# A change to a kernel

A Trainium2 kernel in raw Bass. Each change is traced through the code before it is run; then its result is given, and at the end why.

## The inputs

From the reference program:

~~~python
kernel_name = 'mk_adaln_ffn_d2_seqx_r4_50f7b5'
~~~

The reference program's inputs, by name, type and shape:

~~~text
x: float32 [64, 64, 1024]
cond_512: float32 [64, 128]
L0_cond_weights: float32 [4, 64, 64, 3]
L0_cond_biases: float32 [4, 64]
L0_cond_mod_w: float32 [4, 64, 128]
L0_cond_mod_b: float32 [4, 64]
L0_ffn_identity: float32 [1024, 1024]
L1_cond_weights: float32 [4, 64, 64, 3]
L1_cond_biases: float32 [4, 64]
L1_cond_mod_w: float32 [4, 64, 128]
L1_cond_mod_b: float32 [4, 64]
L1_ffn_W_base: float32 [1024, 1024]
L1_ffn_b_base: float32 [1024]
L1_ffn_lora_A: float32 [16, 8, 1024]
L1_ffn_lora_B: float32 [16, 1024, 8]
L1_ffn_router_W: float32 [16, 1024]
L1_ffn_router_b: float32 [16]
L1_ffn_domain_prior: float32 [16]
L1_ffn_active: int32 [4]
~~~

## The kernel

This version passes the check below. Parts that the changes do not touch are left out, as marked.

~~~python
from contextlib import ExitStack
import concourse.bass as bass
import numpy as np
from concourse import mybir
ALU = mybir.AluOpType
ACT = mybir.ActivationFunctionType
F32 = mybir.dt.float32
F32R = mybir.dt.float32r
I32 = mybir.dt.int32
AX_X = mybir.AxisListType.X
NB, C, L = 64, 64, 1024
P = 128
NPAIR = NB // 2
HL = L // 2
STYLE = 128
NL, K = 4, 3
PAD = 2
NSH = 2 * PAD + 1
MINI = 8
MH = MINI // 2
CHUNKS = L // P
# ... lines 22 to 24 left out
E_TOT, E_ACT, R = 16, 4, 8
ZR = E_ACT * R
NZ = ZR + E_ACT
LORA_SCALE = 16.0 / 8.0
PRIOR_EPS = 1e-12
# ... lines 30 to 36 stand in the diff
def ffn_outs(pairs):
    return 2 * pairs + 2
def stores(pairs):
    return 16 * pairs + 16
def build(nc, a):
    with ExitStack() as ctx:
        def sb(name, shape, dt=F32):
            return ctx.enter_context(nc.sbuf_tensor(name, shape, dt))
        def sem(name):
            return ctx.enter_context(nc.semaphore(name))
        bank = [ctx.enter_context(nc.psum_tensor(f"bank{i}", [P, 512], F32)) for i in range(8)]
        comp_ps, conv_ps, ffn_ps, lora_ps = bank[0:2], bank[2:4], bank[4:6], bank[6]
        x1 = nc.dram_tensor("x1_dram", [NB, C, L], F32, kind="Internal").ap()
        modb = sb("modb", [P, NL])
        bias = sb("bias", [P, NL])
# ... lines 52 to 68 left out
        m1, m2, m3, m4 = mst[:, 0:3], mst[:, 3:7], mst[:, 7:10], mst[:, 10:14]
        pst = sb("pst", [P, 2, 2, C])
# ... lines 71 to 76 left out
        z16, u16 = (w[:, :].rearrange("p (e b m) -> p e b m", e=2, b=NB) for w in win)
# ... lines 78 to 92 left out
        w3_h = [sb(f"w3_h{h}", [P, 2 * P], F32R) for h in range(2)]
        w3_l = [sb(f"w3_l{h}", [P, 2 * P], F32R) for h in range(2)]
# ... lines 95 to 98 left out
        conv = [conv_buf[:, h, :] for h in range(2)]
# ... lines 100 to 122 left out
        z_sum = sb("z_sum", [2 * NZ, P])
# ... lines 124 to 134 left out
        layers = [
# ... lines 136 to 145 left out
        for n, ly in enumerate(layers):
# ... lines 147 to 150 left out
        zs = {k: sem(k) for k in (
            "style_acc pack_ready lora_in ident_made iota_made bias_row_moved ln_in ln_ready sel_ready bt_acc bt_ready ar_acc "
            "lora_late ar_ready bb_acc bb_ready z_acc logit_ready exp_ready zcat_ready zt_acc zt_ready zeroed sta_zero fold_made z_out fold_acc").split()}
        block = ctx.enter_context(nc.Block())
        @block.sync
        def _(sp):
            def load_params(ly):
                s = ly["s"]
                for g in range(2):
                    sp.dma_start(w_in[half(g)], ly["w"].rearrange("l o i k -> o l i k")).then_inc(s["w_load"], 16)
                for g in range(2):
                    if ly["lora"]:
                        sp.dma_start(mw_in[half(g)], ly["mw"].rearrange("l c s -> c l s")).then_inc(s["mw_load"], 16)
                    sp.dma_start(modb[half(g)], ly["mb"].rearrange("l c -> c l"), allow_slow_non_contiguous=True).then_inc(s["params"], 16)
                    sp.dma_start(bias[half(g)], ly["b"].rearrange("l c -> c l"), allow_slow_non_contiguous=True).then_inc(s["params"], 16)
            def load_lora():
                for dst, src in ((act_i[:, :], a["L1_ffn_active"].unsqueeze(0).broadcast_to([P, E_ACT])),
# ... lines 168 to 171 left out
                    sp.dma_start(dst, src).then_inc(zs["lora_in"], 16)
# ... lines 173 to 176 left out
            def load_f(ly, ec):
                sp.dma_start(f_rows[ec % 4][:, :], ly["f"][ec * P:(ec + 1) * P, :]).then_inc(ly["s"][f"f_load{ec % 4}"], 16)
            def load_x(ly, j):
                x_pair = ly["x"].rearrange("(j h) c l -> j c h l", h=2)
                sp.dma_start(xraw[half(0)], x_pair[j]).then_inc(ly["s"]["x_load"], 16)
                sp.dma_start(xraw[half(1), :, 0:L - 1], x_pair[j, :, :, 1:L]).then_inc(ly["s"]["x_load"], 16)
            def rows(t):
                return t.rearrange("(j h) c l -> j (h c) l", h=2)
            def load_res(ly, j):
                sp.dma_start(xres[:, :], rows(ly["x"])[j]).then_inc(ly["s"]["res_load"], 16)
            def store(ly, j):
                sp.dma_start(rows(ly["out"])[j], xout[:, :]).then_inc(ly["s"]["stored"], 16)
            first, second = layers
            load_params(first)
            for n, ly in enumerate(layers):
                s = ly["s"]
                sp.sem_inc(s["stored"], 16)
                if n:
                    sp.wait_ge(first["s"]["stored"], stores(NPAIR))
                    load_ends(ly, EARLY, NPAIR)
                    load_f(ly, 3)
                else:
                    load_ends(ly, 0, NPAIR)
# ... lines 200 to 211 stand in the diff
                    sp.wait_ge(s["edge_ready"], 1)
                    load_params(second)
                    load_lora()
                with sp.Fori(2, NPAIR) as j:
                    sp.wait_ge(s["x_ready"], 2 * j)
                    load_x(ly, j)
                    sp.wait_ge(s["ffn_out"], ffn_outs(j - 1))
                    store(ly, j - 2)
                    load_res(ly, j - 1)
                if not n:
                    sp.wait_ge(s["stored"], stores(EARLY))
                    load_ends(second, 0, EARLY)
                sp.wait_ge(s["ffn_out"], ffn_outs(NPAIR - 1))
                store(ly, NPAIR - 2)
                load_res(ly, NPAIR - 1)
                if not n:
                    sp.wait_ge(s["x_ready"], 2 * NPAIR)
                    sp.wait_ge(s["stored"], stores(1))
                    load_x(second, 0)
                    sp.wait_ge(zs["bb_ready"], 1)
                    for ec in range(2):
                        load_f(second, ec)
                sp.wait_ge(s["ffn_out"], ffn_outs(NPAIR))
# ... lines 235 to 237 left out
            sp.wait_ge(s["stored"], stores(NPAIR))
        @block.gpsimd
        def _(pool):
# ... lines 241 to 253 left out
            for g in range(2):
                pool.wait_ge(zs["fold_made"], g + 1)
                nc.gpsimd.affine_select(out=fold[:, :], in_=fold[:, :], compare_op=ALU.not_equal, fill=1.0, base=-NZ * g,
                                        pattern=[[-1, NZ]], channel_multiplier=1).then_inc(zs["fold_made"], 1)
            for ly in layers:
# ... lines 259 to 264 left out
                def put_edge(j, h):
                    dst = conv[h][:, :]
                    dst = bass.AP(dst.tensor, dst.offset, [list(dst.ap[0]), [HL - 2, 2], [1, 2]])
                    nc.gpsimd.tensor_copy(dst, edge[:, bass.ds(2 * j + h, 1), :, :].rearrange("p b g m -> p (b g) m")
                                          ).then_inc(s["c_edge"], 1)
                def body(j, first=False):
# ... lines 271 to 280 left out
                for i, (at, hi, lo) in enumerate(((9, dmv_h, dmv_l), (0, qst_h, qst_l), (4, tst_h, tst_l))):
                    pool.wait_ge(s["split_hi"], i + 1)
                    nc.gpsimd.tensor_tensor(lo[:, :, :], sta[:, at:at + hi.shape[1]].rearrange("p a q c -> p a (q c)"),
                                            hi[:, :, :].bitcast(F32), ALU.subtract).then_inc(s["split_ready"], 1)
# ... lines 285 to 288 left out
        def _(act):
# ... lines 290 to 319 left out
            def prep(i):
                ly = layers[1]
                if i == 1:
                    prep_late_loads(ly)
                    prep_wt(ly, 0)
                elif i == 2:
                    prep_wt(ly, 1)
                    prep_sqrt(ly)
                elif i == 4:
# ... lines 329 to 334 stand in the diff
                if n == 0:
                    nc.scalar.dma_start(style_in, a["cond_512"]).then_inc(s["style_load"], 16)
                    for g in range(2):
# ... lines 338 to 341 left out
                    prep_mst(ly)
                def fw_high(g0, g1):
                    for g in range(g0, g1):
# ... lines 345 to 353 stand in the diff
                        act.wait_ge(s["conv_acc"], 2 * j)
# ... lines 355 to 401 stand in the diff
                        for h in range(2):
                            if part:
                                act.wait_ge(s["ct_ready"], 4 * j + h + 1)
                            else:
                                act.wait_ge(s["ct_acc"], 2 * j + h + 1)
                            nc.scalar.copy(ct_h[:, ks, h, :],
                                           conv_ps[h][:, :].rearrange("p (k o) -> p k o", o=C)[:, ks, :]).then_inc(s["ct_hi"], 1)
                def gate_exp(j):
                    act.wait_ge(zs["logit_ready"], j + 1)
                    nc.scalar.activation(gate[:, 8:12], gate[:, 4:8], ACT.Exp).then_inc(zs["exp_ready"], 1)
# ... lines 412 to 435 stand in the diff
                    gate_exp(NPAIR - 1)
                    zt_out(NPAIR - 1)
        @block.vector
        def _(dve):
            v = nc.vector
            stt = v.scalar_tensor_tensor
            steps_done = [0, 0]
            def linker(n):
                def link(ins):
                    steps_done[n] += 1
                    ins.then_inc(layers[n]["s"]["chain"], 1)
                    dve.wait_ge(layers[n]["s"]["chain"], steps_done[n])
                return link
# ... lines 449 to 458 left out
            def prep_turned(ly, link):
# ... lines 460 to 464 left out
                v.tensor_copy(mw_t, bank[6][:, :].rearrange("p (l c) -> p l c", l=NL)).then_inc(s["modt"], 1)
                dve.wait_ge(s["w2_acc"], 1)
                v.tensor_copy(wsum_t[:, :, :], bank[7][0:C, :].rearrange("p (l o) -> p l o", l=NL)).then_inc(s["modt"], 1)
            def prep_styles(ly, link):
# ... lines 469 to 473 left out
                v.tensor_tensor(ssq[:, :, :], s_all[:, :, :], s_all[:, :, :], ALU.mult).then_inc(s["s_ready"], 1)
            def prep_scales(ly, link):
                s = ly["s"]
                s_all, lam1, lam2, lam3, lam4, beta = (ly[k] for k in SCALES)
                dve.wait_ge(s["d_acc"], 1)
                v.tensor_scalar(dvar[:, :, :], bank[6][:, 0:NL * NB].rearrange("p (l b) -> p l b", l=NL),
                                SCALE * SCALE, EPS, ALU.mult, ALU.add).then_inc(s["dvar_ready"], 1)
# ... lines 481 to 525 left out
            def prep_split(ly, link):
                for p in range(2):
                    v.tensor_copy(pst[half(p), 1 - p, :, :], wk[half(p), 2, p:p + 2, 0, :])
                    last = v.tensor_copy(pst[half(p), p, 1 - p, :], wk[half(p), 2, 2 * p, 0, :])
                link(last)
                for at, hi in ((9, dmv_h), (0, qst_h), (4, tst_h)):
                    v.tensor_copy(hi[:, :, :], sta[:, at:at + hi.shape[1]].rearrange("p a q c -> p a (q c)")
                                  ).then_inc(ly["s"]["split_hi"], 1)
            def prep_bias(ly, link, i):
                s = ly["s"]
                dve.wait_ge(s["bias_acc"], i + 1)
                lam, add, dst = ((ly["lam2"][:, :], add2[:, :], bc[0]), (ly["lam3"][:, 0:NB], add3[:, :], bc[1]),
                                 (ly["lam4"][:, :], bias[:, 3:4].broadcast_to([P, NB]), ly["beta"]))[i]
                link(v.tensor_tensor(bc[2][:, :], bank[6][:, 0:NB], lam, ALU.mult))
                v.tensor_tensor(dst[:, :], bc[2][:, :], add, ALU.add).then_inc(s["bias_ready"], 1)
# ... lines 541 to 559 left out
            def prep_b_turned(g):
                dve.wait_ge(zs["bt_acc"], g + 1)
                v.tensor_copy(b_t[:, :].rearrange("e (p g) -> e g p", g=CHUNKS)[:, 4 * g:4 * g + 4, :],
                              bank[7][:, :].rearrange("e (g p) -> e g p", g=4)).then_inc(zs["bt_ready"], 1)
# ... lines 564 to 567 left out
            def prep_rows(link):
# ... lines 569 to 572 left out
                v.tensor_copy(const4[:, :], bank[6][:, 256:256 + E_ACT]).then_inc(zs["ar_ready"], 1)
            def prep_b_rows(link):
                dve.wait_ge(zs["bb_acc"], 1)
                for g in range(2):
                    cols = slice(512 * g, 512 * g + 512)
                    v.tensor_copy(bb[0:64, cols], bank[6 + g][0:64, :])
                    link(v.tensor_copy(b_part[64:96, cols].bitcast(F32R), bank[6 + g][64:96, :]))
                    v.tensor_tensor(bb[64:96, cols], bank[6 + g][64:96, :], b_part[64:96, cols], ALU.subtract)
# ... lines 581 to 586 stand in the diff
                    prep_squares(ly, link)
                elif i == 1:
                    prep_turned(ly, link)
                    prep_styles(ly, link)
                elif i == 2:
                    prep_scales(ly, link)
                elif i == 3:
# ... lines 594 to 597 left out
                elif i == 5:
                    prep_bias(ly, link, 0)
                    prep_b_turned(0)
                    prep_bias(ly, link, 1)
                    prep_b_turned(1)
                    prep_prior(link)
                elif i == 6:
# ... lines 605 to 610 stand in the diff
                if not e:
                    dve.wait_ge(s["res_load"], 16 * j + 16)
# ... lines 613 to 615 left out
            for n, ly in enumerate(layers):
                s = ly["s"]
                s_all, lam1, lam2, lam3, lam4, beta = (ly[k] for k in SCALES)
# ... lines 619 to 634 left out
                def fw_low(g0, g1):
                    for g in range(g0, g1):
                        dve.wait_ge(s["fw_hi"], g + 1)
                        at = (slice(None), slice(4 * (g % 2), 4 * (g % 2) + 4), slice((g // 2) * P, (g // 2 + 1) * P))
                        v.tensor_tensor(fw_l[at], bank[6 + g % 2][:, :].rearrange("p (k e) -> p k e", k=4), fw_h[at].bitcast(F32),
                                        ALU.subtract).then_inc(s["fw_ready"], 1)
                def scaled(dst, ps, lam, add, shape, tmp):
                    link(v.tensor_tensor(tmp, ps, lam.broadcast_to(shape), ALU.mult))
                    return v.tensor_tensor(dst, tmp, add.broadcast_to(shape), ALU.add)
                tm = mtmp[:, :]
                def ends_0():
# ... lines 646 to 657 left out
                def ends_1():
                    dve.wait_ge(s["m1_acc"], 1)
                    both = lambda t: t[:, :].unsqueeze(1).unsqueeze(3)
                    scaled(y8[:, :, :, 1:1 + MH], bank[4][:, :].rearrange("p (e b m) -> p e b m", e=2, m=MH), both(lam1), both(add1),
                           [P, 2, NB, MH], tm.rearrange("p (e b m) -> p e b m", e=2, m=MH)).then_inc(s["y8_ready"], 1)
                    link(v.memset(z16[:, :, :, 0::2 * MH + 1], 0.0))
                def ends_2():
# ... lines 665 to 671 stand in the diff
                                    ALU.subtract).then_inc(s["z16_ready"], 1)
                    link(v.memset(u16[:, :, :, 0::2 * MH + 1], 0.0))
# ... lines 674 to 680 stand in the diff
                            link(last)
                    last.then_inc(s["u16_ready"], 1)
# ... lines 683 to 720 stand in the diff
                            s_all[:, 0, bass.ds(2 * j + h, 1)], tw[h][:, 0, :, 0, :]).then_inc(s["t_lo"], 1)
                        dve.wait_ge(s["t_lo"], 2 * j + h + 1)
# ... lines 723 to 728 stand in the diff
                        dve.wait_ge(s["ct_hi"], 4 * j + 2 * part + h + 1)
                        v.tensor_tensor(ct_l[:, ks, h, :], conv_ps[h][:, :].rearrange("p (k o) -> p k o", o=C)[:, ks, :],
                                        ct_h[:, ks, h, :].bitcast(F32), ALU.subtract).then_inc(s["ct_ready"], 1)
                GSTEPS = 7
                def gates(j):
# ... lines 734 to 739 left out
                    v.tensor_scalar(gate[:, 4:8], gate[:, 0:4], gate[:, 12:13], None, ALU.subtract).then_inc(zs["logit_ready"], 1)
# ... lines 741 to 743 left out
                    glink(v.tensor_scalar(gate[:, 0:4], gate[:, 8:12], gate[:, 14:15], LORA_SCALE, ALU.mult, ALU.mult), 5)
                    glink(v.tensor_tensor(za[:, :].rearrange("p (e r) -> p e r", r=R),
                                          lora_ps[:, P:P + ZR].rearrange("p (e r) -> p e r", r=R),
                                          gate[:, 0:4].unsqueeze(2).broadcast_to([P, E_ACT, R]), ALU.mult), 6)
# ... lines 748 to 767 stand in the diff
                ends_4()
# ... lines 769 to 791 stand in the diff
                        ffn_result(ly, NPAIR - 1, e)
        @block.tensor
        def _(pe):
            mm = nc.tensor.matmul
            def three(out, wh, wl, xh, xl, start, stop):
                mm(out, wh, xh, start=start, stop=False, skip_group_check=True)
                mm(out, wh, xl, start=False, stop=False, skip_group_check=True)
                return mm(out, wl, xh, start=False, stop=stop, skip_group_check=True)
            flat = lambda t: t.rearrange("p q c -> p (q c)")
# ... lines 801 to 833 left out
            def prep_bias(ly, i):
                s = ly["s"]
                if i:
                    pe.wait_ge(s["bias_ready"], i)
                else:
                    pe.wait_ge(s["mst_ready"], 1)
                steps = (((1, 3), m2, add1), (range(3), m3, bc[0]), (range(4), m4, bc[1]))[i]
                for k in steps[0]:
                    last = mm(bank[6][:, 0:NB], flat(steps[1][:, k, :, :]), steps[2][:, :], start=(k == steps[0][0]),
                              stop=(k == steps[0][-1]))
                last.then_inc(s["bias_acc"], 1)
# ... lines 845 to 891 left out
            def ffn_chunk(ly, j, k, es=(0, 1)):
                for e in es:
                    cols = slice(512 * e, 512 * e + 512)
                    last = three(ffn_ps[e][:, :], ctf(ct_h, k), ctf(ct_l, k), fw_h[:, k, cols], fw_l[:, k, cols],
                                 k == 0, k == CHUNKS - 1 and not ly["lora"])
                return last
            def ffn_begin(ly, j):
                s = ly["s"]
                pe.wait_ge(s["ct_ready"], 4 * j + 2)
                if ly["lora"]:
                    pe.wait_ge(s["ct_ready"], 4 * j + 4)
                    for k in range(CHUNKS):
                        for part in (ct_h, ct_l):
                            last = mm(lora_ps[0:2 * NZ, 0:P], ar[:, k, :], ctf(part, k), start=(k == 0 and part is ct_h),
                                      stop=(k == CHUNKS - 1 and part is ct_l), skip_group_check=True)
                    last.then_inc(zs["z_acc"], 1)
                pe.wait_ge(s["ffn_out"], ffn_outs(j))
# ... lines 909 to 920 left out
            for n, ly in enumerate(layers):
                s = ly["s"]
                if n == 0:
                    pe.wait_ge(zs["ident_made"], 2)
                    pe.wait_ge(s["style_load"], 16)
                    nc.tensor.transpose(bank[5][:, 0:NB], style_in, ident[0:NB, 0:NB]).then_inc(zs["style_acc"], 1)
# ... lines 927 to 929 left out
                def turn_weights(g0, g1):
                    for g in range(g0, g1):
                        ec = g // 2
                        pe.wait_ge(s[f"f_load{ec % 4}"], 16 * (ec // 4 + 1))
# ... lines 934 to 944 left out
                def ends_1():
                    pe.wait_ge(s["x8_ready"], 1)
                    pe.wait_ge(s["mst_ready"], 1)
                    if n:
                        pe.wait_ge(layers[0]["s"]["ffn_out"], ffn_outs(NPAIR))
                    for sh in range(3):
                        last = mm(bank[4][:, :], flat(m1[:, sh, :, :]), x8[:, :, :, sh:sh + MH].rearrange("p e b m -> p (e b) m"),
                                  start=(sh == 0), stop=(sh == 2))
# ... lines 953 to 974 stand in the diff
                                      start=(e == 0 and i == 0), stop=(i == 3), skip_group_check=True)
                    last.then_inc(s["m4_acc"], 1)
                flat2 = lambda t, g: t[:, 2 * g:2 * g + 2, :].rearrange("p b n -> p (b n)")
                def stage_p(j):
                    for h in range(2):
                        pe.wait_ge(s["w3_ready"], 2 * j + h + 1)
                        for g in range(2):
                            last = three(comp_ps[h][:, g * C:(g + 4) * C], w3_h[h][:, g * P:(g + 1) * P],
                                         w3_l[h][:, g * P:(g + 1) * P], flat2(dmv_h, g), flat2(dmv_l, g), g == 0, g == 1)
                        last.then_inc(s["p_acc"], 1)
                def stage_q(j):
                    pe.wait_ge(s["p_ready"], 2 * j + 2)
                    out = comp_ps[0][:, :].rearrange("p (h r c) -> p h r c", h=2, c=C)
                    for i, (t, rs) in enumerate(Q_STEPS):
                        a0, cnt = 2 * rs[0] - t + 2, len(rs)
                        src = slice(a0, a0 + 2 * cnt - 1, 2)
                        last = three(out[:, :, rs[0] + 2:rs[0] + 2 + cnt, :], qst_h[:, 1 - t, :], qst_l[:, 1 - t, :],
                                     p_h[:, :, src, :], p_l[:, :, src, :], i == 0, i == 3)
                    last.then_inc(s["q_acc"], 1)
                def stage_t(j):
                    for h in range(2):
                        pe.wait_ge(s["q_ready"], 2 * j + h + 1)
                        for i, (d, rs) in enumerate(T_STEPS):
                            u0, cnt = (d + 2 * rs[0]) // 2 + 2, len(rs)
                            src = slice((rs[0] + 2) * C, (rs[0] + 2 + cnt) * C)
                            last = three(comp_ps[1 - h][:, u0 * C:(u0 + cnt) * C], tst_h[:, d + 2, :], tst_l[:, d + 2, :],
                                         q_h[:, h, src], q_l[:, h, src], i == 0, i == len(T_STEPS) - 1)
                        last.then_inc(s["t_acc"], 1)
                def stage_conv(j, h, first=False):
                    pe.wait_ge(s["t_ready"], 2 * j + h + 1)
                    pe.wait_ge(s["x_ready"], 2 * j + h + 1)
                    if not first:
                        pe.wait_ge(s["ct_ready"], 4 * j)
                    for u in range(NSH):
                        last = three(conv_ps[h][:, :], flat(tw[h][:, 0, u, :, :]), flat(tw[h][:, 1, u, :, :]),
                                     x_h[h][:, u:u + HL], x_l[h][:, u:u + HL], u == 0, u == NSH - 1)
                    last.then_inc(s["conv_acc"], 1)
                def stage_turn(j):
                    for h in range(2):
                        pe.wait_ge(s["c_mid"], 2 * j + h + 1)
# ... lines 1015 to 1018 left out
                def fold_z(j):
                    if ly["lora"]:
                        pe.wait_ge(zs["z_out"], j + 1)
                        mm(lora_ps[:, P:P + NZ], z_sum[:, :], fold[:, :], start=True, stop=True).then_inc(zs["fold_acc"], 1)
                def turn_z(j):
                    if ly["lora"]:
                        pe.wait_ge(zs["zcat_ready"], j + 1)
                        nc.tensor.transpose(lora_ps[:, 256:256 + P], zcat[:, :], ident[:, :]).then_inc(zs["zt_acc"], 1)
# ... lines 1027 to 1069 stand in the diff
                ends_4()
                turn_weights(14, 16)
# ... lines 1072 to 1088 stand in the diff
                    stage_conv(j, 0)
                    if step is not None:
                        prep_between(step)
                    stage_conv(j, 1)
                    ffn_chunk(ly, j - 1, 5)
                    stage_turn(j)
# ... lines 1095 to 1106 stand in the diff
                    fold_z(NPAIR - 1)
                    for k in range(CHUNKS - 2):
                        ffn_chunk(ly, NPAIR - 1, k)
                    turn_z(NPAIR - 1)
                    ffn_end(ly, NPAIR - 1)
# ... lines 1112 to 1128 left out
~~~

## The check

Each version is built for the chip and then run in the instruction-level simulator with its race detector on. The run must end, and the outputs must be finite and agree with the reference within bounds. A version can fail by a data race, a semaphore race, a deadlock, NaN or inf, wrong values, a read of memory that it has not written, or a refusal by the build. The simulator fills memory that was never written with NaN and refuses most reads of bytes that still belong to an earlier tile.

## Change 1, to the kernel above

~~~diff
--- before.py
+++ after.py
@@ -30,7 +30,7 @@
 Q_STEPS = [(t, [r for r in range(-2, 2) if -2 <= 2 * r - t <= 2 and not (t == -2 and r == 1)]) for t in (0, -2, -1, 1)]
 T_STEPS = [(0, [-2, -1, 0, 1]), (2, [-2, -1, 0, 1]), (-2, [-1, 0, 1])]
 SCALES = ("s_all", "lam1", "lam2", "lam3", "lam4", "beta")
-PREP, PREPS = 3, 7
+PREP, PREPS = 2, 7
 EARLY = NPAIR - 4
 def half(p):
     return slice(C * p, C * p + C)
@@ -200,12 +200,11 @@
                     for ec in range(4):
                         load_f(ly, ec)
                     load_x(ly, 0)
+                sp.wait_ge(s["x_ready"], 2)
+                load_x(ly, 1)
                 for ec in range(4, CHUNKS):
                     sp.wait_ge(s["fw_acc"], 2 * (ec - 3))
                     load_f(ly, ec)
-                    if ec == 4:
-                        sp.wait_ge(s["x_ready"], 2)
-                        load_x(ly, 1)
                 sp.wait_ge(s["fw_acc"], 2 * CHUNKS)
                 load_res(ly, 0)
                 if not n:
@@ -329,6 +328,13 @@
                     prep_mst(ly)
                 elif i == 5:
                     prep_prior()
+                elif i == PREPS:
+                    act.wait_ge(ly["s"]["split_hi"], 1)
+                    w3_high(ly, 0)
+            def w3_high(ly, j):
+                for h in range(2):
+                    nc.scalar.activation(w3_h[h][:, :], pst[:, :, :, :].rearrange("p a q c -> p (a q c)"), ACT.Copy,
+                                         scale=ly["lam3"][:, bass.ds(2 * j + h, 1)]).then_inc(ly["s"]["w3_hi"], 1)
             for n, ly in enumerate(layers):
                 s = ly["s"]
                 s_all, lam1, lam2, lam3, lam4, beta = (ly[k] for k in SCALES)
@@ -345,9 +351,6 @@
                         act.wait_ge(s["fw_acc"], g + 1)
                         dst = fw_h[:, 4 * (g % 2):4 * (g % 2) + 4, (g // 2) * P:(g // 2 + 1) * P]
                         nc.scalar.copy(dst, bank[6 + g % 2][:, :].rearrange("p (k e) -> p k e", k=4)).then_inc(s["fw_hi"], 1)
-                def w3_high(j, h):
-                    nc.scalar.activation(w3_h[h][:, :], pst[:, :, :, :].rearrange("p a q c -> p (a q c)"), ACT.Copy,
-                                         scale=lam3[:, bass.ds(2 * j + h, 1)]).then_inc(s["w3_hi"], 1)
                 def x_high(j, first=False):
                     act.wait_ge(s["x_load"], 32 * j + 32)
                     if not first:
@@ -355,47 +358,40 @@
                     for h in range(2):
                         nc.scalar.copy(x_h[h][:, PAD:PAD + HL],
                                        xraw[:, h, :].rearrange("p (m q) -> p m q", q=2)[:, :, 0]).then_inc(s["x_hi"], 1)
-                def compose_high(j, first=False, lora=False):
+                def p_high(j):
                     for h in range(2):
                         act.wait_ge(s["p_acc"], 2 * j + h + 1)
                         nc.scalar.activation(p_h[:, h, :, :].rearrange("p a c -> p (a c)"), comp_ps[h][:, 0:5 * C], ACT.Copy,
                                              scale=lam2[:, bass.ds(2 * j + h, 1)]).then_inc(s["p_hi"], 1)
-                    if first and n == 0:
-                        fw_high(0, 2)
-                    if lora:
-                        act.wait_ge(zs["z_acc"], j)
-                        nc.scalar.copy(z_sum[:, :], lora_ps[0:2 * NZ, 0:P]).then_inc(zs["z_out"], 1)
+                def q_high(j):
                     act.wait_ge(s["q_acc"], j + 1)
                     for h in range(2):
                         nc.scalar.activation(q_h[:, h, :], comp_ps[0][:, 4 * C * h:4 * C * (h + 1)], ACT.Copy,
                                              scale=lam1[:, bass.ds(2 * j + h, 1)]).then_inc(s["q_hi"], 1)
-                    if first and n == 0:
-                        fw_high(2, 4)
-                    if lora:
-                        gate_exp(j - 1)
-                    for h in range(2):
-                        w3_high(j + 1, h)
-                    x_high(j, first)
+                def t_high(j):
                     for h in range(2):
                         act.wait_ge(s["t_acc"], 2 * j + h + 1)
                         nc.scalar.activation(tw[h][:, 0, :, 0, :], comp_ps[1 - h][:, 0:NSH * C].rearrange("p (u c) -> p u c", c=C),
                                              ACT.Copy, scale=s_all[:, 0, bass.ds(2 * j + h, 1)]).then_inc(s["t_hi"], 1)
+                def compose_high(j, lora=False):
+                    p_high(j)
+                    if lora:
+                        act.wait_ge(zs["z_acc"], j)
+                        nc.scalar.copy(z_sum[:, :], lora_ps[0:2 * NZ, 0:P]).then_inc(zs["z_out"], 1)
+                    q_high(j)
+                    if lora:
+                        gate_exp(j - 1)
+                    w3_high(ly, j + 1)
+                    x_high(j)
+                    t_high(j)
                     if lora:
                         zt_out(j - 1)
-                def conv_out(j, first=False, step=None):
-                    if first and not n:
-                        fw_high(4, 6)
-                    for h in range(2):
-                        if first and h:
-                            fw_high(6 * (1 - n), 2 + 6 * (1 - n))
-                        act.wait_ge(s["conv_acc"], 2 * j + h + 1)
-                        nc.scalar.activation(conv[h][:, 2:HL - 2], conv_ps[h][:, 2:HL - 2], ACT.Identity,
-                                             scale=lam4[:, bass.ds(2 * j + h, 1)],
-                                             bias=beta[:, bass.ds(2 * j + h, 1)]).then_inc(s["c_mid"], 1)
-                        if not h and step is not None:
-                            prep(step)
-                    if first:
-                        fw_high(2 + 6 * (1 - n), 2 * CHUNKS)
+                def conv_scaled(j, h):
+                    act.wait_ge(s["conv_acc"], 2 * j + h + 1)
+                    nc.scalar.activation(conv[h][:, 2:HL - 2], conv_ps[h][:, 2:HL - 2], ACT.Identity,
+                                         scale=lam4[:, bass.ds(2 * j + h, 1)],
+                                         bias=beta[:, bass.ds(2 * j + h, 1)]).then_inc(s["c_mid"], 1)
+                def turned_high(j, first=False):
                     for part, ks in enumerate((slice(0, 6), slice(6, 8))):
                         if part and not first:
                             act.wait_ge(s["ffn_acc"], 2 * j)
@@ -412,24 +408,64 @@
                 def zt_out(j):
                     act.wait_ge(zs["zt_acc"], j + 1)
                     nc.scalar.copy(zt[0:98, :], lora_ps[0:98, 256:256 + P]).then_inc(zs["zt_ready"], 1)
-                act.wait_ge(s["split_hi"], 1)
-                for h in range(2):
-                    w3_high(0, h)
-                compose_high(0, True)
+                if n == 0:
+                    act.wait_ge(s["split_hi"], 1)
+                    w3_high(ly, 0)
+                p_high(0)
+                if n == 0:
+                    fw_high(0, 2)
+                q_high(0)
+                if n == 0:
+                    fw_high(2, 4)
+                w3_high(ly, 1)
+                x_high(0, True)
+                t_high(0)
                 act.wait_ge(s["bias_ready"], 3)
-                conv_out(0, True)
-                if n == 0:
-                    with act.Fori(1, PREP) as j:
-                        compose_high(j)
-                        conv_out(j)
+                if n == 0:
+                    p_high(1)
+                    fw_high(4, 6)
+                    conv_scaled(0, 0)
+                    q_high(1)
+                    fw_high(6, 8)
+                    conv_scaled(0, 1)
+                else:
+                    conv_scaled(0, 0)
+                    fw_high(0, 2)
+                    p_high(1)
+                    conv_scaled(0, 1)
+                    fw_high(2, 4)
+                    q_high(1)
+                    fw_high(4, 8)
+                w3_high(ly, 2)
+                x_high(1)
+                t_high(1)
+                fw_high(8, 2 * CHUNKS)
+                turned_high(0, True)
+                def body(j, step=None, composed=False):
+                    if not composed:
+                        compose_high(j, ly["lora"])
+                    elif ly["lora"]:
+                        act.wait_ge(zs["z_acc"], j)
+                        nc.scalar.copy(z_sum[:, :], lora_ps[0:2 * NZ, 0:P]).then_inc(zs["z_out"], 1)
+                        gate_exp(j - 1)
+                        zt_out(j - 1)
+                    conv_scaled(j, 0)
+                    if step is not None:
+                        prep(step)
+                    conv_scaled(j, 1)
+                    turned_high(j)
+                body(1, None, True)
+                if n == 0:
                     for step in range(PREPS):
-                        compose_high(PREP + step)
-                        conv_out(PREP + step, False, step)
+                        body(PREP + step, step)
                     act.wait_ge(zs["bb_ready"], 1)
                     nc.scalar.dma_start(bb[97:98, :].bitcast(F32), b_part[96:97, :]).then_inc(zs["bias_row_moved"], 16)
-                with act.Fori(1 if n else PREP + PREPS, NPAIR) as j:
-                    compose_high(j, False, ly["lora"])
-                    conv_out(j)
+                    with act.Fori(PREP + PREPS, NPAIR - 1) as j:
+                        body(j)
+                    body(NPAIR - 1, PREPS)
+                else:
+                    with act.Fori(2, NPAIR) as j:
+                        body(j)
                 if ly["lora"]:
                     act.wait_ge(zs["z_acc"], NPAIR)
                     nc.scalar.copy(z_sum[:, :], lora_ps[0:2 * NZ, 0:P]).then_inc(zs["z_out"], 1)
@@ -581,6 +617,13 @@
                 dve.wait_ge(zs["lora_late"], 32)
                 link(v.tensor_copy(bb[96:97, :], bias_in))
                 v.tensor_tensor(b_part[96:97, :], bias_in, bb[96:97, :].bitcast(F32), ALU.subtract).then_inc(zs["bb_ready"], 1)
+            def low(dst, ps, lam, high):
+                return stt(out=dst, in0=ps, scalar=lam, in1=high.bitcast(F32), op0=ALU.mult, op1=ALU.subtract)
+            def w3_low(ly, j):
+                for h in range(2):
+                    dve.wait_ge(ly["s"]["w3_hi"], 2 * j + h + 1)
+                    low(w3_l[h][:, :], pst[:, :, :, :].rearrange("p a q c -> p (a q c)"), ly["lam3"][:, bass.ds(2 * j + h, 1)],
+                        w3_h[h][:, :]).then_inc(ly["s"]["w3_ready"], 1)
             def prep(i):
                 ly, link = layers[1], linker(1)
                 if i == 0:
@@ -605,6 +648,9 @@
                     prep_bias(ly, link, 2)
                     prep_rows(link)
                     prep_b_rows(link)
+                elif i == PREPS:
+                    prep_split(ly, link)
+                    w3_low(ly, 0)
             def ffn_result(ly, j, e):
                 s = ly["s"]
                 dve.wait_ge(s["ffn_acc"], 2 * j + e + 1)
@@ -665,7 +711,7 @@
                     dve.wait_ge(s["m2_acc"], 1)
                     both = lambda t: t[:, :].unsqueeze(1).unsqueeze(3)
                     for q in range(2):
-                        link(scaled(z16[:, :, :, 1 + q:1 + 2 * MH:2], bank[q][:, :].rearrange("p (e b m) -> p e b m", e=2, m=MH),
+                        link(scaled(z16[:, :, :, 1 + q:1 + 2 * MH:2], bank[4 + q][:, :].rearrange("p (e b m) -> p e b m", e=2, m=MH),
                                     both(lam2), both(add2), [P, 2, NB, MH], tm.rearrange("p (e b m) -> p e b m", e=2, m=MH)))
                     v.tensor_tensor(z16[half(0), 0, :, 1], z16[half(0), 0, :, 1], add2q[half(0), :], ALU.subtract)
                     v.tensor_tensor(z16[half(1), 1, :, 2 * MH], z16[half(1), 1, :, 2 * MH], add2q[half(1), :],
@@ -674,7 +720,7 @@
                 def ends_3():
                     dve.wait_ge(s["m3_acc"], 1)
                     for e in range(2):
-                        last = scaled(u16[:, e, :, 1:1 + 2 * MH], bank[4 + e][:, :].rearrange("p (b m) -> p b m", m=2 * MH),
+                        last = scaled(u16[:, e, :, 1:1 + 2 * MH], bank[2 + e][:, :].rearrange("p (b m) -> p b m", m=2 * MH),
                                       lam3[:, 0:NB].unsqueeze(2), add3[:, :].unsqueeze(2), [P, NB, 2 * MH],
                                       tm.rearrange("p (b m) -> p b m", m=2 * MH))
                         if e == 0:
@@ -683,38 +729,21 @@
                 def ends_4():
                     dve.wait_ge(s["m4_acc"], 1)
                     link(v.tensor_tensor(tm[:, 0:256].rearrange("p (b m) -> p b m", m=4),
-                                         bank[0][:, 0:256].rearrange("p (b m) -> p b m", m=4),
+                                         bank[4][:, 0:256].rearrange("p (b m) -> p b m", m=4),
                                          lam4[:, :].unsqueeze(2).broadcast_to([P, NB, 4]), ALU.mult))
                     v.tensor_scalar(edge[:, :, :, :].rearrange("p b g m -> p (b g m)"), tm[:, 0:256], bias[:, 3:4], None,
                                     ALU.add).then_inc(s["edge_ready"], 1)
-                def low(dst, ps, lam, high):
-                    return stt(out=dst, in0=ps, scalar=lam, in1=high.bitcast(F32), op0=ALU.mult, op1=ALU.subtract)
-                def w3_low(j, h):
-                    dve.wait_ge(s["w3_hi"], 2 * j + h + 1)
-                    low(w3_l[h][:, :], pst[:, :, :, :].rearrange("p a q c -> p (a q c)"), lam3[:, bass.ds(2 * j + h, 1)],
-                        w3_h[h][:, :]).then_inc(s["w3_ready"], 1)
-                def compose_low(j, lora=False, first=False):
+                def p_low(j):
                     for h in range(2):
                         dve.wait_ge(s["p_hi"], 2 * j + h + 1)
                         low(p_l[:, h, :, :].rearrange("p a c -> p (a c)"), comp_ps[h][:, 0:5 * C], lam2[:, bass.ds(2 * j + h, 1)],
                             p_h[:, h, :, :].rearrange("p a c -> p (a c)")).then_inc(s["p_ready"], 1)
-                    if first:
-                        if ly is layers[0]:
-                            for i in range(3):
-                                prep_bias(ly, link, i)
-                            fw_low(0, 2)
+                def q_low(j):
                     dve.wait_ge(s["q_hi"], 2 * j + 2)
                     for h in range(2):
                         low(q_l[:, h, :], comp_ps[0][:, 4 * C * h:4 * C * (h + 1)], lam1[:, bass.ds(2 * j + h, 1)],
                             q_h[:, h, :]).then_inc(s["q_ready"], 1)
-                    if first and n == 0:
-                        fw_low(2, 4)
-                    if lora:
-                        gates(j - 1)
-                    for h in range(2):
-                        w3_low(j + 1, h)
-                    if first and n == 0:
-                        ends_0()
+                def t_low(j):
                     for h in range(2):
                         dve.wait_ge(s["t_hi"], 2 * j + h + 1)
                         low(tw[h][:, 1, :, 0, :], comp_ps[1 - h][:, 0:NSH * C].rearrange("p (u c) -> p u c", c=C),
@@ -723,6 +752,13 @@
                         v.tensor_copy(tw[h][half(1), :, :, 1, :], tw[h][half(0), :, :, 0, :].bitcast(F32))
                         v.tensor_copy(tw[h][half(0), :, 1:NSH, 1, :], tw[h][half(1), :, 0:NSH - 1, 0, :].bitcast(F32)
                                       ).then_inc(s["t_ready"], 1)
+                def compose_low(j, lora=False):
+                    p_low(j)
+                    q_low(j)
+                    if lora:
+                        gates(j - 1)
+                    w3_low(ly, j + 1)
+                    t_low(j)
                 def turned_low(j, part):
                     ks = (slice(0, 6), slice(6, 8))[part]
                     for h in range(2):
@@ -748,20 +784,42 @@
                     v.tensor_copy(zcat[:, 2 * ZR:3 * ZR].bitcast(F32R), za[:, :])
                     glink(v.tensor_copy(zcat[:, 0:ZR].bitcast(F32R), za[:, :]), 7)
                     v.tensor_tensor(zcat[:, ZR:2 * ZR], za[:, :], zcat[:, 0:ZR], ALU.subtract).then_inc(zs["zcat_ready"], 1)
-                for h in range(2):
-                    w3_low(0, h)
-                compose_low(0, first=True)
-                if n:
+                if n == 0:
+                    w3_low(ly, 0)
+                    p_low(0)
+                    for i in range(3):
+                        prep_bias(ly, link, i)
+                    fw_low(0, 2)
+                    q_low(0)
+                    fw_low(2, 4)
+                    w3_low(ly, 1)
+                    ends_0()
+                    t_low(0)
+                    p_low(1)
+                    ends_1()
+                    fw_low(4, 6)
+                    q_low(1)
+                    fw_low(6, 8)
+                    ends_2()
+                    w3_low(ly, 2)
+                else:
+                    p_low(0)
+                    q_low(0)
+                    w3_low(ly, 1)
+                    t_low(0)
                     for e in range(2):
                         ffn_result(layers[0], NPAIR - 1, e)
-                    fw_low(0, 6)
+                    fw_low(0, 2)
+                    p_low(1)
+                    fw_low(2, 4)
+                    q_low(1)
+                    fw_low(4, 6)
+                    w3_low(ly, 2)
                     ends_0()
                     ends_1()
-                else:
-                    ends_1()
-                    fw_low(4, 6)
-                fw_low(6, 8)
-                ends_2()
+                    fw_low(6, 8)
+                    ends_2()
+                t_low(1)
                 fw_low(8, 12)
                 ends_3()
                 fw_low(12, 14)
@@ -769,23 +827,27 @@
                 fw_low(14, 16)
                 for part in range(2):
                     turned_low(0, part)
-                def body(j, step=None):
-                    compose_low(j, ly["lora"])
+                def body(j, step=None, composed=False):
+                    if not composed:
+                        compose_low(j, ly["lora"])
+                    elif ly["lora"]:
+                        gates(j - 1)
                     if step is not None:
                         prep(step)
                     turned_low(j, 0)
                     ffn_result(ly, j - 1, 0)
                     ffn_result(ly, j - 1, 1)
                     turned_low(j, 1)
-                if n == 0:
-                    with dve.Fori(1, PREP) as j:
-                        body(j)
+                body(1, None, True)
+                if n == 0:
                     for step in range(PREPS):
                         body(PREP + step, step)
-                with dve.Fori(1 if n else PREP + PREPS, NPAIR) as j:
-                    body(j)
-                if n == 0:
-                    prep_split(layers[1], linker(1))
+                    with dve.Fori(PREP + PREPS, NPAIR - 1) as j:
+                        body(j)
+                    body(NPAIR - 1, PREPS)
+                else:
+                    with dve.Fori(2, NPAIR) as j:
+                        body(j)
                 if n:
                     gates(NPAIR - 1)
                     for e in range(2):
@@ -953,22 +1015,22 @@
                     last.then_inc(s["m1_acc"], 1)
                 def ends_2():
                     pe.wait_ge(s["y8_ready"], 1)
-                    pe.wait_ge(s["t_ready"], 2)
                     for i, (q, sh) in enumerate(((1, 1), (0, 0), (1, 0), (0, -1))):
-                        last = mm(bank[q][:, :], flat(m2[:, i, :, :]),
+                        last = mm(bank[4 + q][:, :], flat(m2[:, i, :, :]),
                                   y8[:, :, :, 1 + sh:1 + sh + MH].rearrange("p e b m -> p (e b) m"),
                                   start=(i < 2), stop=(i >= 2))
                     last.then_inc(s["m2_acc"], 1)
                 def ends_3():
                     pe.wait_ge(s["z16_ready"], 1)
+                    pe.wait_ge(s["c_mid"], 2)
                     for e in range(2):
                         for sh in range(3):
-                            last = mm(bank[4 + e][:, :], flat(m3[:, sh, :, :]), z16[:, e, :, sh:sh + 2 * MH],
+                            last = mm(bank[2 + e][:, :], flat(m3[:, sh, :, :]), z16[:, e, :, sh:sh + 2 * MH],
                                       start=(sh == 0), stop=(sh == 2))
                     last.then_inc(s["m3_acc"], 1)
                 def ends_4():
                     pe.wait_ge(s["u16_ready"], 1)
-                    out4 = bank[0][:, 0:4 * NB].rearrange("p (b e m) -> p b e m", e=2, m=2)
+                    out4 = bank[4][:, 0:4 * NB].rearrange("p (b e m) -> p b e m", e=2, m=2)
                     for e in range(2):
                         for i in range(4):
                             last = mm(out4[:, :, e, :], flat(m4[:, i, :, :]), u16[:, e, :, MH * e + i:MH * e + i + 3:2],
@@ -1027,43 +1089,51 @@
                 if ly["lora"]:
                     pe.wait_ge(zs["bias_row_moved"], 16)
                     pe.wait_ge(zs["fold_made"], 3)
-                if n:
-                    ffn_begin(layers[0], NPAIR - 1)
-                    ffn_chunk(layers[0], NPAIR - 1, 0)
                 pe.wait_ge(s["split_ready"], 1)
                 stage_p(0)
-                if n:
-                    ffn_chunk(layers[0], NPAIR - 1, 1)
-                else:
+                if n == 0:
                     for i in range(3):
                         prep_bias(ly, i)
                     turn_weights(0, 2)
+                else:
+                    ffn_begin(layers[0], NPAIR - 1)
+                    for k in (0, 1):
+                        ffn_chunk(layers[0], NPAIR - 1, k)
                 pe.wait_ge(s["split_ready"], 2)
                 stage_q(0)
-                if n:
+                if n == 0:
+                    turn_weights(2, 4)
+                else:
                     for k in (2, 3):
                         ffn_chunk(layers[0], NPAIR - 1, k)
-                else:
-                    turn_weights(2, 4)
                 pe.wait_ge(s["split_ready"], 3)
                 stage_t(0)
-                if n:
+                if n == 0:
+                    pe.wait_ge(s["t_ready"], 2)
+                    stage_p(1)
+                    ends_1()
+                    turn_weights(4, 6)
+                    stage_conv(0, 0, True)
+                    stage_q(1)
+                    turn_weights(6, 8)
+                    ends_2()
+                    stage_conv(0, 1, True)
+                else:
                     for k in (4, 5):
                         ffn_chunk(layers[0], NPAIR - 1, k)
                     ffn_end(layers[0], NPAIR - 1)
                     stage_conv(0, 0, True)
                     turn_weights(0, 2)
+                    pe.wait_ge(s["t_ready"], 2)
+                    stage_p(1)
                     stage_conv(0, 1, True)
-                    turn_weights(2, 6)
+                    turn_weights(2, 4)
+                    stage_q(1)
+                    turn_weights(4, 6)
                     ends_1()
-                else:
-                    ends_1()
-                    turn_weights(4, 6)
-                    stage_conv(0, 0, True)
-                turn_weights(6, 8)
-                ends_2()
-                if not n:
-                    stage_conv(0, 1, True)
+                    turn_weights(6, 8)
+                    ends_2()
+                stage_t(1)
                 turn_weights(8, 12)
                 ends_3()
                 turn_weights(12, 14)
@@ -1072,17 +1142,20 @@
                 pe.wait_ge(s["fw_ready"], 2 * CHUNKS)
                 stage_turn(0)
                 pe.wait_ge(s["edge_ready"], 1)
-                def body(j, step=None):
-                    stage_p(j)
+                def body(j, step=None, composed=False):
+                    if not composed:
+                        stage_p(j)
                     ffn_begin(ly, j - 1)
                     ffn_chunk(ly, j - 1, 0)
                     if not ly["lora"]:
                         ffn_chunk(ly, j - 1, 1, (0,))
-                    stage_q(j)
+                    if not composed:
+                        stage_q(j)
                     fold_z(j - 1)
                     ffn_chunk(ly, j - 1, 1, (0, 1) if ly["lora"] else (1,))
                     ffn_chunk(ly, j - 1, 2)
-                    stage_t(j)
+                    if not composed:
+                        stage_t(j)
                     for k in (3, 4):
                         ffn_chunk(ly, j - 1, k)
                     turn_z(j - 1)
@@ -1095,12 +1168,11 @@
                     ffn_end(ly, j - 1)
                     if step is not None:
                         prep_after(step)
-                if n == 0:
-                    with pe.Fori(1, PREP) as j:
-                        body(j)
+                body(1, None, True)
+                if n == 0:
                     for step in range(PREPS):
                         body(PREP + step, step)
-                with pe.Fori(1 if n else PREP + PREPS, NPAIR) as j:
+                with pe.Fori(2 if n else PREP + PREPS, NPAIR) as j:
                     body(j)
                 if n:
                     ffn_begin(ly, NPAIR - 1)
~~~

### Trace

1. Hunks in diff order.
 - `PREP` goes 3→2; the prep steps run in pairs 2 to 8.
 - SP: `load_x(ly, 1)` moves ahead of the `load_f` loop (xraw, x_ready, x_load).
 - ACT: `prep(PREPS)` runs layer 1's `w3_high(ly, 0)` (pst, w3_h, w3_hi). `compose_high` splits into p/q/t parts, and the start is reordered so that pair 1 is composed early.
 - DVE: `low` and `w3_low` move out; `prep(PREPS)` does `prep_split` and `w3_low(ly, 0)`. `ends_2` reads banks 4,5; `ends_3` banks 2,3; `ends_4` bank 4. The start is reordered per layer.
 - PE: the ends matmuls use the same new banks, with a `c_mid` wait in `ends_3`; the start is reordered; `body` gains `composed`.

2. Trip counts. Layer 0: the start composes pairs 0 and 1; `body(1, None, True)`; steps 0..6 give pairs 2..8; ACT and DVE run `Fori(9, 31)` plus `body(31, 7)`, and PE runs `Fori(9, 32)`. Each covers 1..31. Layer 1 runs body(1), then 2..31. The counts agree.

3. Does layer 1's early `prep_split` overwrite dmv_h, qst_h, tst_h or pst while layer 0 uses them? It follows `compose_low(31)`, whose `t_low(31)` waits `t_hi` ≥ 64. ACT raises that after `t_acc` 64, so PE has finished p, q and t of pair 31. ACT's last layer 0 read of pst is `w3_high(ly, 32)`, and `w3_low(ly, 32)` waits `w3_hi` 66. ACT's new write of w3_h waits `split_hi` ≥ 1, which follows that DVE read in program order, with a `link` wait between. Closed by those waits and, for DVE's own read of pst in `w3_low(ly, 32)`, by the `t_lo` wait in `t_low(31)`.

4. Banks. `ends_2` writes banks 4,5 after `y8_ready`, which comes after DVE read bank 4 in `ends_1`. In layer 1 the earlier `ffn_out` wait for `ffn_outs(NPAIR)` on PE covers layer 0's use of both banks. `ends_3` writes conv banks 2,3 after `c_mid` ≥ 2, so ACT has read both conv results. `ends_4` reuses bank 4 after `u16_ready`, later than z16. `stage_p(1)` waits `t_ready` 2 before overwriting comp banks. The Trainium skill calls for guarding PSUM by bank, and these waits do so. Bank 5's old style use has its reader among left-out lines; DVE's later y8 work rests on the styles.

5. Does `t_high(1)` overwrite tw while `conv(0)` reads it? PE issues `stage_t(1)` after both `stage_conv(0, h)` in each layer; the Trainium skill states that matmuls complete in program order, so `t_acc` 3 follows. `x_high(1)` waits `conv_acc` 2. Closed.

6. Layer 0 start, as a dependency walk. PE: p(1), ends_1, turn 4-5, conv(0,0), q(1), turn 6-7, ends_2, conv(0,1), t(1). DVE: ends_0, t_low(0), p_low(1), ends_1, fw_low 4-5, q_low(1), fw_low 6-7, ends_2, `w3_low(ly, 2)`, t_low(1). ACT: p_high(1), fw_high 4-5, conv_scaled(0,0), q_high(1), fw_high 6-7, conv_scaled(0,1), `w3_high(ly, 2)`, x_high(1). Here DVE runs `ends_0` and `ends_1` before it asks for pair 2's w3, so PE passes ends_1 and turn 6-7, and ACT reaches `w3_high(ly, 2)`. SP's early wait on `x_ready` 2 needs only f chunks 0 and 1, loaded before. No cycle.

7. Layer 1 start, the same walk. ACT after `conv_scaled(0, 1)`: `fw_high(2, 4)`, `q_high(1)`, `fw_high(4, 8)`, then `w3_high(ly, 2)`. DVE: `q_low(1)`, `fw_low(4, 6)`, `w3_low(ly, 2)`, `ends_0()`, `ends_1()`, `fw_low(6, 8)`. PE: `stage_q(1)`, `turn_weights(4, 6)`, `ends_1()`, `turn_weights(6, 8)`, `ends_2()`.

8. Can DVE pass `w3_low(ly, 2)`? It waits `w3_hi` ≥ 2*2 + 0 + 1 = 5. Layer 1's `w3_hi` has 2 from `prep(PREPS)` and 2 from `w3_high(ly, 1)`: 4. The fifth comes from `w3_high(ly, 2)`, behind `fw_high(4, 8)` in ACT's stream. That loop has g = 4, 5, 6, 7 and executes `act.wait_ge(s["fw_acc"], g + 1)`; g = 6 needs `fw_acc` 7.

9. `fw_acc` 7 belongs to g = 6 of `turn_weights(6, 8)`, which PE issues only after `ends_1()`. PE's `ends_1` starts with `pe.wait_ge(s["x8_ready"], 1)`. The natural producer is DVE's `ends_0`, which prepares the x8 that this first ends stage reads; its body is left out. On DVE, `ends_0()` stands after `w3_low(ly, 2)`. The increment itself is not printed, but the printed sequence fits: `ends_1` on DVE raises `y8_ready` for PE's `ends_2`, and `ends_2` raises `z16_ready` for `ends_3`.

10. So there is a closed loop: DVE at `w3_low(ly, 2)` waits for ACT's fifth `w3_hi`; ACT at g = 6 waits for PE's `fw_acc` 7; PE at `ends_1` waits for `x8_ready`, which DVE raises later. No queue can step past its wait. The removed order had no such edge: DVE ran `fw_low(0, 6)`, `ends_0()` and `ends_1()` before any w3 of pair 2, which came in the first body.

11. Could an earlier failure come first? The new operands are the same copies, activations and matmuls at other bank indices; GpSimd receives no PSUM operand. The index 64 into lam3 in `w3_high(ly, 32)` occurred in the old loop's last trip as well; the left-out width of lam3 is not altered. The layer 0 accesses traced above are each closed by a wait.

12. Weighing: steps 8 to 10 give a stop that holds on every schedule, at the start of layer 1, with one link (the producer of `x8_ready`) inferred from the naming pattern. The remaining accesses close. The forecast is a hang in which DVE, ACT and PE wait on each other.

Verdict before the run: it deadlocks (chance of passing: 6 in 100).

### Result

The version deadlocked.

~~~text
DeadlockException: Deadlock detected!
simulate(): machine quiescent with 13 timeline(s) still parked — deadlock:
  Core 0: DVE waits for ACT, ACT waits for PE, PE waits for DVE.
  The program has branches, so an instruction said to be still to come may never run.
  Core 0: DVE is stuck at I-1833 (TensorScalarPtr, kernel.py:621): w3_hi_1 (Sem203) is 4 and must be >= 5. ACT I-855 (Activation, kernel.py:336) would add 1, but comes 2 instructions after I-852, where ACT is stuck; 3 more instructions would add to it.
  Core 0: ACT is stuck at I-852 (TensorCopy, kernel.py:353): fw_acc_1 (Sem195) is 6 and must be >= 7. PE I-4013 (Matmult, kernel.py:1004) would add 1, but comes 8 instructions after I-4004, where PE i
~~~

## Trying a fix

Steps 7 to 10 found it: DVE's `w3_low(ly, 2)` sees `w3_hi_1` at 4, needing 5; ACT's `fw_high(4, 8)` sees `fw_acc_1` at 6, needing 7; PE waits for DVE, its line cut off. DVE must run `ends_0()` before that wait, as in layer 0.

~~~diff
--- before.py
+++ after.py
@@ -815,9 +815,9 @@
                     q_low(1)
                     fw_low(4, 6)
-                    w3_low(ly, 2)
                     ends_0()
                     ends_1()
                     fw_low(6, 8)
                     ends_2()
+                    w3_low(ly, 2)
                 t_low(1)
                 fw_low(8, 12)
~~~

DVE now reaches `ends_0()`, so PE can pass `ends_1()` and `turn_weights(6, 8)`, and ACT can reach `w3_high(ly, 2)`. The low halves stand before `t_low(1)`, as in layer 0, and the counts are unchanged. PE needs them only at `stage_p(2)`. The risk is a race that the hang hid, in the reordered start of layer 1 or through left-out lines; the printed waits show none, so a pass is more likely. Chance of passing: 80 in 100.

The patched version passed the check.

The run confirms that the new DVE order ends the hang and that the check finds no fault behind it; the patched version was not run on a chip. It cures the fault and keeps the early composition of pair 1, but gives up running `w3_low(ly, 2)` ahead of `ends_0()`, `ends_1()` and `ends_2()`. "DVE must run `ends_0()` before that wait" is too strong: ACT could instead issue `w3_high(ly, 2)` before g = 6. That `ends_0` frees PE rests on its left-out body.

## Why change 1 failed

The rule comes from the code: a stream stands at an unmet wait, so an increment that another engine needs must not lie behind a wait which needs that engine's later work. Before the change, layer 1's DVE reached pair 2's `w3_low` only in the first loop body, after all five ends stages. The overview skill page says that engines run their own streams and synchronize only through semaphores, so a chip would hang too (not run).

The trace in hindsight. Steps 8 to 10 decided it, and they hold.

Step 9 rested on left-out lines: the producer of `x8_ready` was inferred from names. The message confirms that PE waits for DVE, and the pass after `ends_0()` was moved ahead of `w3_low(ly, 2)` fits the inference, though `ends_1()` and `ends_2()` moved with it. Step 4 left bank 5's style reader to left-out lines, and step 11 the width of lam3; the pass of the patched version, which keeps both, found no fault there in the simulator.

Step 6's finding of no cycle in layer 0 is settled for the simulator, since the stuck semaphores are layer 1's and the patched version, with layer 0's order untouched, ran to its end.

To carry over. When a prologue is reordered on several engines at once, write the new streams side by side for each layer and check every wait's count against what its producer can issue before its own next blocked wait.
